# A change to a kernel

A Trainium2 kernel in raw Bass for eight cores. Each change is traced through the code before it is run; then its result is given, and at the end why.

## The inputs

From the reference program:

~~~python
kernel_name = 'mk_xattn_seq_d2_seqx_r8_3f70e7'
~~~

The reference program's inputs, by name, type and shape, before any split over the cores:

~~~text
x: float32 [32, 64, 256]
ctx_1024: float32 [32, 64, 128]
pos_1xS: int32 [1, 64]
mask_BxS_ik0: int32 [32, 64]
L0_xattn_W_mem: float32 [256, 128]
L0_xattn_W_gate: float32 [256, 512]
L0_xattn_b_gate: float32 [256]
L0_xattn_norm_w: float32 [256]
L1_xattn_ln_in_w: float32 [256]
L1_xattn_ln_post_attn_w: float32 [256]
L1_xattn_ln_post_cross_w: float32 [256]
L1_xattn_v_qkv: float32 [256, 768]
L1_xattn_l_qkv: float32 [256, 768]
L1_xattn_v_dense: float32 [256, 256]
L1_xattn_l_dense: float32 [256, 256]
L1_xattn_cq_w: float32 [256, 128]
L1_xattn_ckv_w: float32 [128, 256]
L1_xattn_cdense_w: float32 [128, 256]
L1_xattn_v_gate: float32 [256, 688]
L1_xattn_v_up: float32 [256, 688]
L1_xattn_v_down: float32 [688, 256]
L1_xattn_l_gate: float32 [256, 688]
L1_xattn_l_up: float32 [256, 688]
L1_xattn_l_down: float32 [688, 256]
~~~

## The kernel

This version passes the check below. Parts that the changes do not touch are left out, as marked.

~~~python
from contextlib import ExitStack
import concourse.bass as bass
from concourse import mybir
F32 = mybir.dt.float32
F32R = mybir.dt.float32r
I32 = mybir.dt.int32
ALU = mybir.AluOpType
ACT = mybir.ActivationFunctionType
AX_X = mybir.AxisListType.X
P = 128
B, S, D, C = 32, 64, 256, 128
CORES = 8
TOK = B * S // CORES
NT = TOK // P
KD = D // P
E = 2
HEADS = 16
HD, CHD = D // HEADS, C // HEADS
PAIRS = HEADS // 2
INNER = 688
FULL = INNER // P
LEFT = INNER - FULL * P
UNITS = FULL + 1
WIDE = 2 * P
PARTS = tuple(min(WIDE, INNER - at) for at in range(0, INNER, WIDE))
EPS = 1e-6
MASKED = -1e30
VB, CVB = 2 * HD + 2, 2 * CHD + 2
GU = 2 * INNER
QKV = 3 * D
STAGE = 8 * P
RING = 5
EPS_COL = D
AT_LN = P + S + 8
AT_TRIG = AT_LN + 3 * KD
AT_POS = AT_TRIG + 2 * HD
AT_MASK = AT_POS + S
FIXED = 5 * S
def build_program(nc, a, out):
    with ExitStack() as ctx:
        def sb(name, shape, dt=F32):
            return ctx.enter_context(nc.sbuf_tensor(name, shape, dt))
        def sem(name):
            return ctx.enter_context(nc.semaphore(name))
        def sems(name, n):
            return [sem(f"{name}{k}") for k in range(n)]
        qkv_hi, qkv_lo = sb("qkv_hi", [P, KD, E, QKV], F32R), sb("qkv_lo", [P, KD, E, QKV], F32R)
        gu_hi, gu_lo = sb("gu_hi", [P, KD * E * GU], F32R), sb("gu_lo", [P, KD * E * GU], F32R)
        down_hi, down_lo = sb("down_hi", [P, UNITS, E * D], F32R), sb("down_lo", [P, UNITS, E * D], F32R)
        stage = sb("stage", [P, RING, STAGE])
        w_late = sb("w_late", [P, 2 * C + KD * C + 2 * D])
        fixed = sb("fixed", [P, FIXED])
        dense_hi, dense_lo = sb("dense_hi", [P, KD, E * D], F32R), sb("dense_lo", [P, KD, E * D], F32R)
        with (nc.sbuf_tensor("xw", [P, KD * C + KD * TOK + TOK], F32) as xw,
              nc.sbuf_tensor("w_gate_x", [P, KD * D], F32) as w_gate_x,
              nc.sbuf_tensor("w_l0", [P, 2 * C + KD * D + 2 * D], F32) as w_l0,
              nc.sbuf_tensor("q0", [P, TOK], F32) as q0,
              nc.sbuf_tensor("p0", [P, 2, P], F32) as p0,
              nc.sbuf_tensor("am", [P, TOK], F32) as am,
              nc.sbuf_tensor("b_hi", [1, D], F32R) as b_hi,
              nc.sbuf_tensor("b_lo", [1, D], F32R) as b_lo,
              nc.sbuf_tensor("norm0", [P, D], F32) as norm0):
            pass
        h = sb("h", [P, NT, INNER])
        h_hi, h_lo = sb("h_hi", [P, UNITS, TOK], F32R), sb("h_lo", [P, UNITS, TOK], F32R)
        t_hi, t_lo = sb("t_hi", [P, KD, E, TOK], F32R), sb("t_lo", [P, KD, E, TOK], F32R)
        f = sb("f", [P, NT, D + 1])
        res = sb("res", [P, NT, D + 1])
        sm = sb("sm", [P, NT, 2, 512])
        v_tok = sb("v_tok", [P, NT, D])
        q_t = sb("q_t", [P, NT, 2, P])
        kblk = sb("kblk", [P, NT, 2, 2, P])
        vblk = sb("vblk", [P, NT, 2, PAIRS, VB])
        ckblk = sb("ckblk", [P, 4, TOK])
        cvblk = sb("cvblk", [P, NT, 2, PAIRS, CVB])
        ctx_n = sb("ctx_n", [P, NT, D])
        ctx_hi, ctx_lo = sb("ctx_hi", [P, NT, KD, P], F32R), sb("ctx_lo", [P, NT, KD, P], F32R)
        mi_hi, mi_lo = sb("mi_hi", [P, NT, D], F32R), sb("mi_lo", [P, NT, D], F32R)
        x2_t = sb("x2_t", [P, NT, KD, P])
        cq_t = sb("cq_t", [P, NT, P])
        cctx_n = sb("cctx_n", [P, NT, C])
        cctx_t = sb("cctx_t", [P, NT, P])
        y = sb("y", [P, NT, D])
        diag = sb("diag", [P, NT, E, P], F32R)
        ident, causal, consts = fixed[:, 0:P], fixed[:, P:P + S], fixed[:, P + S:P + S + 8]
        ln = fixed[:, AT_LN:AT_LN + 3 * KD].rearrange("p (n k) -> p n k", n=3)
        trig_tab = fixed[0:S, AT_TRIG:AT_TRIG + 2 * HD]
        pos_i = fixed[0:S, AT_POS:AT_POS + S].bitcast(I32)
        mask_in = fixed[:, AT_MASK:AT_MASK + 2 * NT].bitcast(I32).rearrange("p (n t) -> p n t", n=2)
        ident_r, minus_r, causal_r = sb("ident_r", [P, P], F32R), sb("minus_r", [P, P], F32R), sb("causal_r", [P, S], F32R)
        qkv_scale = sb("qkv_scale", [P, KD])
        b_row = sb("b_row", [1, D])
        ones_row = sb("ones_row", [1, P], F32R)
        mask_is1, pick, pick_half = sb("mask_is1", [P, 2, NT]), sb("pick", [P, E, NT]), sb("pick_half", [P, E, NT])
        pos_f, pos_neg = sb("pos_f", [S, S]), sb("pos_neg", [S, S])
        onehot = sb("onehot", [S, 2, S])
        trig, trig_s = sb("trig", [P, 2, HD]), sb("trig_s", [P, NT, 2, HD])
        top0, sum0 = sb("top0", [P, NT]), sb("sum0", [P, 2, NT])
        top = sb("top", [P, NT, 2, 8], F32R)
        inv = sb("inv", [P, NT, PAIRS, 2])
        mean_sq, rms = sb("mean_sq", [P, 4, NT]), sb("rms", [P, 4, NT])
        both, minus_half = sb("both", [P, NT]), sb("minus_half", [P, 1])
        idle = sb("idle", [P, 2 * P], F32R)
        ps = ctx.enter_context(nc.psum_tensor("ps", [P, 8, 512], F32))
        at_c = KD * C + KD * TOK
        w_mem, x_t = xw[:, 0:KD * C], xw[:, KD * C:at_c].rearrange("p (k n) -> p k n", k=KD)
        c_t, c_tok = xw[:, at_c:], w_l0[:, 0:2 * C].rearrange("p (b c) -> p b c", b=2)
        at_ctx = 2 * C + KD * D
        w_gate_m = w_l0[:, 2 * C:at_ctx]
        w_ctx = w_l0[:, at_ctx:]
        at_cq, at_cdense = 2 * C, 2 * C + KD * C
        w_ckv, w_cq = w_late[:, 0:2 * C], w_late[:, at_cq:at_cdense]
        w_cdense, ln_mlp = w_late[:, at_cdense:at_cdense + D], w_late[:, at_cdense + D:]
        def SC(t, c):
            return 4 * t + c
        def G(t):
            return 4 * t + 2
        def H(t):
            return 4 * t + 3
        def strip_bank(t, j):
            return (SC(t, 0), SC(t, 1), G(t), H(t))[j]
        def half_banks(t, c):
            return ps[:, strip_bank(t, 2 * c):strip_bank(t, 2 * c) + 2, 0:2 * P]
        def part_bank(t, j):
            return (SC(t, 0), SC(t, 1), G(t))[j]
        def turned_bank(t, j):
            return (H(t), SC(t, 0), SC(t, 1))[j]
        GM, TRIG, XT, Q0 = SC(0, 1), SC(0, 1), SC(1, 1), H(1)
        CK, CV = SC(0, 0), SC(0, 1)
        def tile(t):
            return slice(t * P, (t + 1) * P)
        def inner(n):
            return slice(0, P if n < FULL else LEFT)
        def blocks_of(j):
            return range(2 * j, 2 * j + (2 if j < len(PARTS) - 1 else UNITS - 2 * j))
        def gu_part(w, j, k, e):
            width = 2 * PARTS[j]
            at = KD * E * 2 * WIDE * j + (k * E + e) * width
            return w[:, at:at + width]
        chunks = [(a["w_qkv"][k, e], P, QKV, qkv_hi[:, k, e], qkv_lo[:, k, e]) for k in range(KD) for e in range(E)]
        DENSE_CHUNK = len(chunks)
        chunks += [(a["w_dense"], P, KD * E * D, dense_hi[:, :, :].rearrange("p k n -> p (k n)"),
                    dense_lo[:, :, :].rearrange("p k n -> p (k n)"))]
        GU_CHUNK = len(chunks)
        for j, width in enumerate(PARTS):
          for k in range(KD):
            at = KD * E * 2 * WIDE * j + k * E * 2 * width
            cols = slice(at, at + E * 2 * width)
            chunks.append((a["w_gu"][:, cols], P, cols.stop - cols.start, gu_hi[:, cols], gu_lo[:, cols]))
        DOWN_CHUNK = len(chunks)
        dh, dl = (w[:, 0:FULL].rearrange("p n c -> p (n c)") for w in (down_hi, down_lo))
        for n in range(0, FULL, 2):
            cols = slice(n * E * D, min(n + 2, FULL) * E * D)
            chunks.append((a["w_down"][:, cols], P, cols.stop - cols.start, dh[:, cols], dl[:, cols]))
        chunks.append((a["w_down_left"], LEFT, E * D, down_hi[0:LEFT, FULL], down_lo[0:LEFT, FULL]))
        def turn(n):
            return n // RING + 1
        def h_part(t, j):
            return h[:, t, j * WIDE:j * WIDE + PARTS[j]]
        def part_count(t, j):
            return t * len(PARTS) + j + 1
        def turned_parts(t, j):
            bank = ps[:, turned_bank(t, j), 0:2 * P].rearrange("p (n c) -> p n c", c=P)
            n = 2 * j
            if j < len(PARTS) - 1:
                return [(h_hi[:, n:n + 2, tile(t)], h_lo[:, n:n + 2, tile(t)], bank)]
            return [(h_hi[:, n, tile(t)], h_lo[:, n, tile(t)], bank[:, 0]),
                    (h_hi[0:LEFT, n + 1, tile(t)], h_lo[0:LEFT, n + 1, tile(t)], bank[0:LEFT, 1])]
        def down_chunk(n):
            return DOWN_CHUNK + (n // 2 if n < FULL else (FULL + 1) // 2)
        xw_in, fixed_in, gate_m_in, c_tok_in, gate_x_in, b_in, norm_in, late_in = (
            sem(n) for n in "xw_in fixed_in gate_m_in c_tok_in gate_x_in b_in norm_in late_in".split())
        stored = sem("stored")
        raw_in, w_hi_r, w_lo_r = (sems(n, RING) for n in "raw_in w_hi_r w_lo_r".split())
        zeroed, filled, scale_r, cq_w_r = sem("zeroed"), sem("filled"), sem("scale_r"), sem("cq_w_r")
        pos_done, trig_mm, trig_r, gm_mm, gm_r = (sem(n) for n in "pos_done trig_mm trig_r gm_mm gm_r".split())
        mask_set, is1, pick_v, picks, half_r, diag_r = (
            sem(n) for n in "mask_set is1 pick_v picks half_r diag_r".split())
        ck_mm, ck_r, cv_r = sem("ck_mm"), sem("ck_r"), sem("cv_r")
        idle_set, b_hi_r, b_lo_r = sem("idle_set"), sem("b_hi_r"), sem("b_lo_r")
        q0_mm, q0_r, sc0_mm, top0_r, low0_r, exp0_r, sum0_r, inv0_r, p0_r = (
            sem(n) for n in "q0_mm q0_r sc0_mm top0_r low0_r exp0_r sum0_r inv0_r p0_r".split())
        p0t_mm, p0t_r, am_mm, am_r, mcz_mm, tanh_r, gated, fused, g_r, xt_mm = (
            sem(n) for n in "p0t_mm p0t_r am_mm am_r mcz_mm tanh_r gated fused g_r xt_mm".split())
        sq_r, vsum_r, rms_r, x1_r = sems("sq_r", 4), sem("vsum_r"), sems("rms_r", 4), sem("x1_r")
        ft_mm, ft_hi, ft_lo, qk_mm, v_mm, v_r, vb_r = (
            sem(n) for n in "ft_mm ft_hi ft_lo qk_mm v_mm v_r vb_r".split())
        trigs_r, rope_parts, q_rope, k_rope, qt_mm, kt_mm, qt_r, kb_r = (
            sem(n) for n in "trigs_r rope_parts q_rope k_rope qt_mm kt_mm qt_r kb_r".split())
        s_mm, top_r, low_r, exp_r, pt_mm, pt_r = (sems(n, 2) for n in "s_mm top_r low_r exp_r pt_mm pt_r".split())
        pv_mm, inv_r, ctx_r = sems("pv_mm", 2), sems("inv_r", 2), sems("ctx_r", 2)
        ctxt_mm, ctx_hi_r, ctx_lo_r, dense_mm, x2_v, x2_r = (
            sem(n) for n in "ctxt_mm ctx_hi_r ctx_lo_r dense_mm x2_v x2_r".split())
        x2t_mm, x2t_r, cq_mm, cq_r = sem("x2t_mm"), sem("x2t_r"), sem("cq_mm"), sem("cq_r")
        cctxt_mm, cctxt_r, cd_mm, x3_r = sem("cctxt_mm"), sem("cctxt_r"), sem("cd_mm"), sem("x3_r")
        mi_r, mi_hi_r, mi_lo_r, mit_hi_mm, mit_lo_mm, mit_hi_r, mit_lo_r = (
            sem(n) for n in "mi_r mi_hi_r mi_lo_r mit_hi_mm mit_lo_mm mit_hi_r mit_lo_r".split())
        gu_mm, ht_mm, th_r, tg_r, h_r, h_hi_r, h_lo_r, down_mm, y_v, y_r = (
            sem(n) for n in "gu_mm ht_mm th_r tg_r h_r h_hi_r h_lo_r down_mm y_v y_r".split())
        def f32(ap):
            return ap.bitcast(F32)
        block = ctx.enter_context(nc.Block())
        @block.sync
        def _(sp):
            def load_chunk(n):
                src, rows, cols = chunks[n][:3]
                if n >= RING:
                    sp.wait_ge(w_lo_r[n % RING], turn(n - RING))
                sp.dma_start(stage[0:rows, n % RING, 0:cols], src).then_inc(raw_in[n % RING], 16)
            sp.dma_start(xw[:, :], a["xw"]).then_inc(xw_in, 16)
            sp.dma_start(fixed[:, :], a["fixed"]).then_inc(fixed_in, 16)
            sp.dma_start(w_l0[:, 2 * C:at_ctx + D], a["w_gate_m"]).then_inc(gate_m_in, 16)
            sp.dma_start(w_l0[:, 0:2 * C], a["c_tok"]).then_inc(c_tok_in, 16)
            sp.dma_start(w_gate_x[:, :], a["w_gate_x"]).then_inc(gate_x_in, 16)
            sp.dma_start(b_row[:, :], a["b_gate"]).then_inc(b_in, 16)
            load_chunk(0)
# ... lines 217 to 224 left out
                sp.wait_ge(y_r, t + 1)
                sp.dma_start(out[t], y[:, t, :]).then_inc(stored, 16)
            sp.wait_ge(stored, 16 * NT)
        @block.scalar
        def _(act):
            def copy(out_, in_, scale=1.0):
                return act.activation(out_, in_, ACT.Copy, scale=scale)
            def split_chunk(n):
                _, rows, cols, hi, _ = chunks[n]
                act.wait_ge(raw_in[n % RING], 16 * turn(n))
                copy(hi, stage[0:rows, n % RING, 0:cols]).then_inc(w_hi_r[n % RING], 1)
            def squares(n, t):
                return (sm[:, t, 0, :], sm[:, t, 1, :], kblk[:, t].rearrange("p m e n -> p (m e n)"),
                        vblk[:, t].rearrange("p b h c -> p (b h c)"))[n]
            def mean_square(n, t, x, width):
                act.activation(squares(n, t)[:, 0:width], x[:, t, 0:width],
                               ACT.Square, scale=float(D) ** -0.5,
                               accum_out=mean_sq[:, n, t:t + 1]).then_inc(sq_r[n], 1)
            def ck_blocks():
                act.wait_ge(ck_mm, 1)
                for m in range(4):
                    last = copy(ckblk[:, m, :], ps[:, CK, 0:TOK], consts[:, 2 + m:3 + m])
                last.then_inc(ck_r, 1)
            def q0_out(t):
                act.wait_ge(q0_mm, 1)
                copy(q0[:, tile(t)], ps[:, Q0, tile(t)], float(D) ** -0.5).then_inc(q0_r, 1)
            def bias_high():
                act.wait_ge(b_in, 16)
                copy(b_hi[:, :], b_row[:, :]).then_inc(b_hi_r, 1)
            def exp0(t):
                act.wait_ge(low0_r, t + 1)
                p = p0[:, 0, t * S:(t + 1) * S]
                act.activation(p, p, ACT.Exp).then_inc(exp0_r, 1)
            def gm_out():
                act.wait_ge(gm_mm, 1)
                copy(w_ctx[:, D:2 * D], ps[:, GM, 0:D]).then_inc(gm_r, 1)
            def p0_t_out(t):
                act.wait_ge(p0t_mm, t + 1)
                r = slice(64 * t, 64 * t + 64)
                copy(p0[r, 1, :], ps[r, SC(t, 0), 0:P]).then_inc(p0t_r, 1)
            def am_out(t):
                act.wait_ge(am_mm, t + 1)
                copy(am[:, tile(t)], ps[:, H(t), 0:P]).then_inc(am_r, 1)
            def trig_out():
                act.wait_ge(trig_mm, 1)
                copy(trig[:, :, :], ps[:, TRIG, 0:2 * HD]).then_inc(trig_r, 1)
            def mask_tables():
                act.wait_ge(fixed_in, 16)
                copy(ident_r[:, :], ident)
                copy(minus_r[:, :], ident, -1.0)
                copy(causal_r[:, :], causal).then_inc(mask_set, 1)
            def diagonals(t):
                act.wait_ge(picks, 1)
                for e in range(E):
                    last = copy(diag[:, t, e, :], ident, pick[:, e, t:t + 1])
                last.then_inc(diag_r, 1)
            def gate(t):
                act.wait_ge(mcz_mm, t + 1)
                act.activation(f[:, t, 0:D], ps[:, G(t), D:2 * D], ACT.Tanh, scale=0.5).then_inc(tanh_r, 1)
            def squares_f(t):
                act.wait_ge(fused, t + 1)
                mean_square(0, t, f, D + 1)
            def squares_g(t):
                act.wait_ge(g_r, t + 1)
                mean_square(1, t, res, D)
            def split_ft(t):
                act.wait_ge(ft_mm, t + 1)
                act.wait_ge(scale_r, 1)
                for k in range(KD):
                    copy(t_hi[:, k, :, tile(t)], ps[:, H(t), k * E * P:(k + 1) * E * P].rearrange("p (e n) -> p e n", e=E),
                         qkv_scale[:, k:k + 1]).then_inc(ft_hi, 1)
            def trig_scale(t):
                act.wait_ge(rms_r[1], t + 1)
                if t == 0:
                    act.wait_ge(trig_r, 1)
                copy(trig_s[:, t], trig[:, :, :], rms[:, 1, t:t + 1]).then_inc(trigs_r, 1)
            def residual(t):
                act.wait_ge(rms_r[0], t + 1)
                copy(res[:, t, 0:D], res[:, t, 0:D], rms[:, 0, t:t + 1]).then_inc(x1_r, 1)
            def values_out(t):
                act.wait_ge(v_mm, t + 1)
                act.wait_ge(rms_r[1], t + 1)
                copy(v_tok[:, t, :], ps[:, H(t), 0:D], rms[:, 1, t:t + 1]).then_inc(v_r, 1)
            def fill_vblk(t):
                act.wait_ge(v_r, t + 1)
                v = v_tok[:, t, :].rearrange("p (h e c) -> p h e c", h=PAIRS, e=2)
                for b in range(2):
                    for e in range(2):
                        last = copy(vblk[64 * e:64 * e + 64, t, b, :, e * HD:(e + 1) * HD], v[64 * b:64 * b + 64, :, e, :])
                last.then_inc(vb_r, 1)
            def q_out(t):
                act.wait_ge(qt_mm, t + 1)
                copy(q_t[:, t, :, :], ps[:, G(t), 0:2 * P]).then_inc(qt_r, 1)
            def probs(t, k, c):
                act.wait_ge(low_r[k], 2 * t + c + 1)
                if k == 1:
                    act.wait_ge(rms_r[2], t + 1)
                act.activation(sm[:, t, c, :].rearrange("p (j n) -> p j n", j=2), half_banks(t, c), ACT.Exp, scale=float(HD) ** -0.5 if k == 0 else rms[:, 2, t:t + 1]
                               ).then_inc(exp_r[k], 1)
            def probs_t_out(t, k, c):
                act.wait_ge(pt_mm[k], 2 * t + c + 1)
                copy(sm[:, t, c, :], ps[:, SC(t, c), :]).then_inc(pt_r[k], 1)
            def ctx_t_out(t):
                act.wait_ge(ctxt_mm, t + 1)
                copy(ctx_hi[:, t], ps[:, G(t), 0:D].rearrange("p (k n) -> p k n", k=KD)).then_inc(ctx_hi_r, 1)
            def squares_x2(t):
                act.wait_ge(x2_r, t + 1)
                mean_square(2, t, res, D + 1)
            def x2_t_out(t):
                act.wait_ge(x2t_mm, t + 1)
                copy(x2_t[:, t], ps[:, G(t), 0:D]).then_inc(x2t_r, 1)
            def cq_out(t):
                act.wait_ge(cq_mm, t + 1)
                copy(cq_t[:, t, :], ps[:, G(t), 2 * P:3 * P], float(CHD) ** -0.5).then_inc(cq_r, 1)
            def cctx_t_out(t):
                act.wait_ge(cctxt_mm, t + 1)
                copy(cctx_t[:, t, :], ps[:, G(t), 3 * P:4 * P]).then_inc(cctxt_r, 1)
            def squares_x3(t):
                act.wait_ge(x3_r, t + 1)
                mean_square(3, t, res, D + 1)
            def mi_high(t):
                act.wait_ge(mi_r, t + 1)
                act.wait_ge(rms_r[3], t + 1)
                copy(mi_hi[:, t, :], f[:, t, 0:D], rms[:, 3, t:t + 1]).then_inc(mi_hi_r, 1)
            def mi_high_out(t):
                act.wait_ge(mit_hi_mm, t + 1)
                copy(t_hi[:, :, :, tile(t)], ps[:, G(t), :].rearrange("p (k e n) -> p k e n", k=KD, e=E)
                     ).then_inc(mit_hi_r, 1)
            def tanh_part(t, j):
                act.wait_ge(gu_mm, part_count(t, j))
                act.activation(h_part(t, j), ps[:, part_bank(t, j), 0:PARTS[j]], ACT.Tanh, scale=0.5).then_inc(th_r, 1)
            def split_h(t, j):
                act.wait_ge(ht_mm, part_count(t, j))
                for hi, _, turned in turned_parts(t, j):
                    last = copy(hi, turned)
                last.then_inc(h_hi_r, 1)
            act.preload_act_table(ACT.Exp)
            q0_out(0)
            q0_out(1)
            bias_high()
            exp0(0)
            exp0(1)
            diagonals(0)
            diagonals(1)
            gm_out()
            p0_t_out(0)
            p0_t_out(1)
            am_out(0)
            am_out(1)
            split_chunk(1)
            gate(0)
            trig_out()
            gate(1)
            split_chunk(2)
            split_ft(0)
            squares_f(0)
            squares_g(0)
            split_ft(1)
            squares_f(1)
            squares_g(1)
            mask_tables()
            trig_scale(0)
            values_out(0)
            fill_vblk(0)
            trig_scale(1)
            q_out(0)
# ... lines 391 to 452 left out
        def _(dve):
            def split_hi(n):
                _, rows, cols, hi, _ = chunks[n]
                dve.wait_ge(raw_in[n % RING], 16 * turn(n))
                dve.tensor_copy(hi, stage[0:rows, n % RING, 0:cols]).then_inc(w_hi_r[n % RING], 1)
            def split_lo(n):
                _, rows, cols, hi, lo = chunks[n]
                dve.wait_ge(w_hi_r[n % RING], turn(n))
                dve.tensor_tensor(lo, stage[0:rows, n % RING, 0:cols], f32(hi), ALU.subtract).then_inc(w_lo_r[n % RING], 1)
            def lo_part(out_, full, hi_part):
                return dve.tensor_tensor(out_, full, f32(hi_part), ALU.subtract)
            def weighted_sum(out_, in0, factor, in1):
                return dve.scalar_tensor_tensor(out=out_, in0=in0, scalar=factor, in1=in1, op0=ALU.mult, op1=ALU.add)
            def idle_zeros():
                dve.memset(f32(idle[:, :]), 0.0).then_inc(idle_set, 1)
            def fixed_columns():
                for x in (f, res):
                    dve.memset(x[:, :, EPS_COL:EPS_COL + 1], (EPS * D) ** 0.5)
                dve.memset(f32(ones_row[:, :]), 1.0).then_inc(zeroed, 1)
            def ones_in_blocks():
                dve.wait_ge(zeroed, 2)
                for e in range(2):
                    dve.memset(vblk[64 * e:64 * e + 64, :, :, :, 2 * HD + e:2 * HD + e + 1], 1.0)
                    last = dve.memset(cvblk[64 * e:64 * e + 64, :, :, :, 2 * CHD + e:2 * CHD + e + 1], 1.0)
                last.then_inc(filled, 1)
            def less_top0(t):
                src, p, highest = ps[:, SC(t, 0), 0:S], p0[:, 0, t * S:(t + 1) * S], top0[:, t:t + 1]
                dve.wait_ge(sc0_mm, t + 1)
                dve.tensor_reduce(highest, src, AX_X, ALU.max).then_inc(top0_r, 1)
                dve.wait_ge(top0_r, t + 1)
                dve.tensor_tensor(p, src, highest.to_broadcast([P, S]), ALU.subtract).then_inc(low0_r, 1)
            def shares0(t):
                p, total, inverse = p0[:, 0, t * S:(t + 1) * S], sum0[:, 0, t:t + 1], sum0[:, 1, t:t + 1]
                dve.wait_ge(exp0_r, t + 1)
                dve.tensor_reduce(total, p, AX_X, ALU.add).then_inc(sum0_r, 1)
                dve.wait_ge(sum0_r, t + 1)
                dve.reciprocal(inverse, total).then_inc(inv0_r, 1)
                dve.wait_ge(inv0_r, t + 1)
                dve.tensor_tensor(p, p, inverse.to_broadcast([P, S]), ALU.mult).then_inc(p0_r, 1)
            def mask_bits():
                dve.wait_ge(fixed_in, 16)
                dve.tensor_scalar(mask_is1[:, :, :], mask_in, 1.0, None, ALU.is_equal).then_inc(is1, 1)
            def pick_first():
                dve.wait_ge(is1, 1)
                dve.scalar_tensor_tensor(out=pick[:, 0, :], in0=mask_is1[:, 0, :], scalar=consts[:, 6:7],
                                         in1=mask_is1[:, 1, :], op0=ALU.mult, op1=ALU.mult).then_inc(pick_v, 1)
            def pick_second():
                dve.wait_ge(pick_v, 1)
                dve.tensor_scalar(pick[:, 1, :], pick[:, 0, :], -1.0, 1.0, ALU.mult, ALU.add).then_inc(picks, 1)
            def picks_half():
                dve.wait_ge(picks, 1)
                dve.tensor_scalar(pick_half[:, :, :], pick[:, :, :], 0.5, None, ALU.mult).then_inc(half_r, 1)
            def bias_low():
                dve.wait_ge(b_hi_r, 1)
                lo_part(b_lo[:, :], b_row[:, :], b_hi[:, :]).then_inc(b_lo_r, 1)
            def positions():
                dve.wait_ge(fixed_in, 16)
                dve.tensor_copy(pos_f[:, :], pos_i).then_inc(pos_done, 1)
                dve.wait_ge(pos_done, 1)
                dve.tensor_scalar(pos_neg[:, :], pos_f[:, :], 0.0, float(S), ALU.is_lt, ALU.mult).then_inc(pos_done, 1)
                dve.wait_ge(pos_done, 2)
                dve.tensor_tensor(pos_f[:, :], pos_f[:, :], pos_neg[:, :], ALU.add).then_inc(pos_done, 1)
                dve.wait_ge(pos_done, 3)
                dve.tensor_scalar(pos_f[:, :], pos_f[:, :], 0.0, float(S - 1), ALU.max, ALU.min).then_inc(pos_done, 1)
                dve.wait_ge(pos_done, 4)
                dve.tensor_scalar(onehot[:, :, :], pos_f[:, :].unsqueeze(1).to_broadcast([S, 2, S]),
                                  consts[0:S, 7:8], None, ALU.is_equal).then_inc(pos_done, 1)
            def fuse(t):
                x = f[:, t, 0:D]
                dve.wait_ge(tanh_r, t + 1)
                dve.scalar_tensor_tensor(out=x, in0=x, scalar=1.0, in1=ps[:, G(t), 0:D],
                                         op0=ALU.add, op1=ALU.mult).then_inc(gated, 1)
                dve.wait_ge(gated, t + 1)
                dve.wait_ge(xt_mm, 1)
                weighted_sum(x, x, 0.5, ps[:, XT, t * D:(t + 1) * D]).then_inc(fused, 1)
            def weigh(t):
                dve.wait_ge(fused, t + 1)
                dve.wait_ge(norm_in, 16)
                dve.tensor_tensor(res[:, t, 0:D], f[:, t, 0:D], norm0[:, :], ALU.mult).then_inc(g_r, 1)
            def split_ft(t):
                dve.wait_ge(ft_hi, KD * (t + 1))
                for k in range(KD):
                    dve.scalar_tensor_tensor(
                        out=t_lo[:, k, :, tile(t)], in0=ps[:, H(t), k * E * P:(k + 1) * E * P].rearrange("p (e n) -> p e n", e=E),
                        scalar=qkv_scale[:, k:k + 1], in1=f32(t_hi[:, k, :, tile(t)]), op0=ALU.mult, op1=ALU.subtract
                    ).then_inc(ft_lo, 1)
            def rotary(t, part):
                dve.wait_ge(trigs_r, t + 1)
                dve.wait_ge(qk_mm, t + 1)
                cols = slice(part * D, (part + 1) * D)
                ra, rb, qk = sm[:, t, 0, cols], ps[:, SC(t, part), 0:D], ps[:, G(t), cols]
                dve.tensor_tensor(ra.rearrange("p (h c) -> p h c", c=HD), qk.rearrange("p (h c) -> p h c", c=HD),
# ... lines 545 to 553 left out
            def k_out(t):
                dve.wait_ge(kt_mm, t + 1)
                k = ps[:, H(t), D:2 * D].rearrange("p (m n) -> p m n", m=2)
                dve.tensor_tensor(kblk[:, t], k.unsqueeze(2).to_broadcast([P, 2, 2, P]),
                                  consts[:, 0:2].unsqueeze(1).unsqueeze(3).to_broadcast([P, 2, 2, P]), ALU.mult).then_inc(kb_r, 1)
            def highest(t, k, c):
                dve.wait_ge(s_mm[k], 2 * t + c + 1)
                dve.tensor_reduce(top[:, t, c, :].rearrange("p (j g) -> p j g", j=2),
                                  half_banks(t, c).rearrange("p j (g s) -> p j g s", s=S), AX_X, ALU.max).then_inc(top_r[k], 1)
# ... lines 563 to 573 left out
            def cv_blocks():
                dve.wait_ge(ck_mm, 1)
                cv = ps[:, CV, 0:TOK].rearrange("p (t h e c) -> p t h e c", t=NT, h=PAIRS, e=2)
                for b in range(2):
                    for e in range(2):
                        last = dve.tensor_copy(cvblk[64 * e:64 * e + 64, :, b, :, e * CHD:(e + 1) * CHD],
                                    cv[64 * b:64 * b + 64, :, :, e, :])
                last.then_inc(cv_r, 1)
            def ctx_t_low(t):
                dve.wait_ge(ctx_hi_r, t + 1)
                lo_part(ctx_lo[:, t], ps[:, G(t), 0:D].rearrange("p (k n) -> p k n", k=KD), ctx_hi[:, t]).then_inc(ctx_lo_r, 1)
            def add_dense(t):
                dve.wait_ge(x1_r, t + 1)
                dve.wait_ge(dense_mm, t + 1)
                dve.wait_ge(picks, 1)
                weighted_sum(res[:, t, 0:D], ps[:, H(t), 0:D], pick[:, 0, t:t + 1], res[:, t, 0:D]).then_inc(x2_v, 1)
                dve.wait_ge(x2_v, t + 1)
                weighted_sum(res[:, t, 0:D], ps[:, H(t), D:2 * D], pick[:, 1, t:t + 1], res[:, t, 0:D]).then_inc(x2_r, 1)
            def x3_weigh(t):
                dve.wait_ge(x3_r, t + 1)
                dve.wait_ge(late_in, 16)
                dve.tensor_tensor(f[:, t, 0:D], res[:, t, 0:D], ln_mlp, ALU.mult).then_inc(mi_r, 1)
            def add_cross(t):
                dve.wait_ge(cd_mm, t + 1)
                dve.tensor_tensor(res[:, t, 0:D], ps[:, H(t), 0:D], res[:, t, 0:D], ALU.add).then_inc(x3_r, 1)
            def mi_low(t):
                dve.wait_ge(mi_hi_r, t + 1)
                dve.scalar_tensor_tensor(out=mi_lo[:, t, :], in0=f[:, t, 0:D], scalar=rms[:, 3, t:t + 1],
                                         in1=f32(mi_hi[:, t, :]), op0=ALU.mult, op1=ALU.subtract).then_inc(mi_lo_r, 1)
            def mi_low_out(t):
                dve.wait_ge(mit_lo_mm, t + 1)
                dve.tensor_copy(t_lo[:, :, :, tile(t)], ps[:, H(t), :].rearrange("p (k e n) -> p k e n", k=KD, e=E)
                                ).then_inc(mit_lo_r, 1)
            def mlp(t, j):
                x, width, bank = h_part(t, j), PARTS[j], ps[:, part_bank(t, j), :]
                dve.wait_ge(th_r, part_count(t, j))
                dve.scalar_tensor_tensor(out=x, in0=x, scalar=1.0, in1=bank[:, 0:width],
                                         op0=ALU.add, op1=ALU.mult).then_inc(tg_r, 1)
                dve.wait_ge(tg_r, part_count(t, j))
                dve.tensor_tensor(x, x, bank[:, width:2 * width], ALU.mult).then_inc(h_r, 1)
            def h_low(t, j):
                dve.wait_ge(h_hi_r, part_count(t, j))
                for hi, lo, turned in turned_parts(t, j):
                    last = lo_part(lo, turned, hi)
                last.then_inc(h_lo_r, 1)
            def result(t):
                dve.wait_ge(half_r, 1)
                dve.wait_ge(down_mm, t + 1)
                weighted_sum(res[:, t, 0:D], ps[:, H(t), 0:D], pick_half[:, 0, t:t + 1], res[:, t, 0:D]).then_inc(y_v, 1)
                dve.wait_ge(y_v, t + 1)
                second = ps[:, H(t), D:2 * D]
                if t == NT - 1:
                    second = ps[:, G(t), 0:D]
                    dve.wait_ge(down_mm, t + 2)
                weighted_sum(y[:, t, :], second, pick_half[:, 1, t:t + 1], res[:, t, 0:D]).then_inc(y_r, 1)
            idle_zeros()
            fixed_columns()
            ones_in_blocks()
            less_top0(0)
            mask_bits()
            pick_first()
            less_top0(1)
            shares0(0)
            pick_second()
            shares0(1)
            picks_half()
            bias_low()
            positions()
            split_hi(0)
            split_lo(0)
            split_lo(1)
            fuse(0)
            weigh(0)
            fuse(1)
            split_hi(3)
            split_ft(0)
            weigh(1)
            split_ft(1)
            rotary(0, 1)
            rotary(0, 0)
            k_out(0)
            rotary(1, 1)
            rotary(1, 0)
            highest(0, 0, 0)
            highest(0, 0, 1)
# ... lines 659 to 698 left out
            def split_lo(n):
                _, rows, cols, hi, lo = chunks[n]
                pool.wait_ge(w_hi_r[n % RING], turn(n))
                pool.tensor_tensor(lo, stage[0:rows, n % RING, 0:cols], f32(hi), ALU.subtract).then_inc(w_lo_r[n % RING], 1)
            def root(n, t):
                pool.wait_ge(sq_r[n], t + 1)
                pool.tensor_tensor(rms[:, n, t:t + 1], mean_sq[:, n, t:t + 1], minus_half[:, :], ALU.pow
                                   ).then_inc(rms_r[n], 1)
            def root_both(t):
                pool.wait_ge(sq_r[0], t + 1)
                pool.wait_ge(sq_r[1], t + 1)
                pool.tensor_scalar(both[:, t:t + 1], mean_sq[:, 0, t:t + 1], EPS, mean_sq[:, 1, t:t + 1],
                                   ALU.mult, ALU.add).then_inc(vsum_r, 1)
                pool.wait_ge(vsum_r, t + 1)
                pool.tensor_tensor(rms[:, 1, t:t + 1], both[:, t:t + 1], minus_half[:, :], ALU.pow
                                   ).then_inc(rms_r[1], 1)
            def zero_blocks():
                pool.memset(minus_half[:, :], -0.5)
                pool.memset(vblk[:, :, :, :, :], 0.0)
                pool.memset(cvblk[:, :, :, :, :], 0.0).then_inc(zeroed, 1)
            def qkv_scales():
                pool.wait_ge(fixed_in, 16)
                pool.tensor_tensor(qkv_scale[:, :], ln[:, 0, :], ln[:, 2, :], ALU.mult).then_inc(scale_r, 1)
            def cross_q_weights():
                pool.wait_ge(late_in, 16)
                for k in range(KD):
                    last = pool.tensor_tensor(w_cq[:, k * C:(k + 1) * C], w_cq[:, k * C:(k + 1) * C],
                                              ln[:, 1, k:k + 1].to_broadcast([P, C]), ALU.mult)
                last.then_inc(cq_w_r, 1)
# ... lines 728 to 752 left out
        def _(pe):
            def mm(o, lhs, rhs, start=True, stop=True):
                return pe.matmul(o, lhs, rhs, start=start, stop=stop, skip_group_check=True)
            def product(o, lh, ll, rh, rl, start=False, stop=False):
                mm(o, lh, rh, start, False)
                mm(o, lh, rl, False, False)
                return mm(o, ll, rh, False, stop)
            def keep_warm(n, bank):
                for _ in range(n):
                    mm(ps[:, bank, 0:2 * P], idle[:, 0:P], idle[:, :])
            def idle_product(bank):
                mm(ps[:, bank, 0:2 * P], idle[:, 0:P], idle[:, :])
            def warm_start():
                idle_product(H(0))
            def warm_gate():
                pe.wait_ge(p0t_r, 1)
                idle_product(SC(0, 0))
            def warm_keys(t):
                pe.wait_ge(v_r, t + 1)
                idle_product(H(t))
            def warm_half(t, k):
                pe.wait_ge(exp_r[k], 2 * t + 1)
                idle_product(SC(t, 1))
            def warm_probs(t, k):
                pe.wait_ge(exp_r[k], 2 * t + 2)
                idle_product(G(t))
            def warm_dense(t):
                pe.wait_ge(ctx_lo_r, t + 1)
                idle_product(G(t))
            def warm_cross(t):
                pe.wait_ge(x2_r, t + 1)
                idle_product(H(t))
            def warm_norm():
                pe.wait_ge(pt_r[1], 1)
                idle_product(SC(0, 0))
            def gate_bias(t):
                pe.wait_ge(zeroed, 2)
                pe.wait_ge(b_lo_r, 1)
                for part in (b_hi, b_lo):
                    mm(ps[:, G(t), D:2 * D], ones_row[:, :], part[:, :], False, False)
            def q0_product():
                pe.wait_ge(xw_in, 16)
                for k in range(KD):
                    last = mm(ps[:, Q0, 0:TOK], w_mem[:, k * C:(k + 1) * C], x_t[:, k, :], k == 0, k == KD - 1)
                last.then_inc(q0_mm, 1)
            def gm_product():
                pe.wait_ge(gate_m_in, 16)
                for k in range(KD):
                    last = mm(ps[:, GM, 0:D], w_mem[:, k * C:(k + 1) * C], w_gate_m[:, k * D:(k + 1) * D], k == 0, k == KD - 1)
                last.then_inc(gm_mm, 1)
            def trig_product():
                pe.wait_ge(pos_done, 5)
                pe.wait_ge(gm_r, 1)
                mm(ps[:, TRIG, 0:2 * HD], onehot[:, :, :], trig_tab).then_inc(trig_mm, 1)
            def gate_x(t, k):
                pe.wait_ge(gate_x_in, 16)
                z = ps[:, G(t), D:2 * D]
                mm(z, x_t[:, k, tile(t)], w_gate_x[:, k * D:(k + 1) * D], k == 0, False)
            def x_tokens():
                pe.wait_ge(xw_in, 16)
                pe.wait_ge(fixed_in, 16)
                for t in range(NT):
                    for k in range(KD):
                        at = (t * KD + k) * P
                        last = pe.transpose(ps[:, XT, at:at + P], x_t[:, k, tile(t)], ident)
                last.then_inc(xt_mm, 1)
            def scores0(t):
                pe.wait_ge(q0_r, t + 1)
                for b in range(2):
                    c = slice(t * P + b * S, t * P + (b + 1) * S)
                    last = mm(ps[64 * b:64 * b + 64, SC(t, 0), 0:S], q0[:, c], c_t[:, c])
                last.then_inc(sc0_mm, 1)
            def probs0_t(t):
                pe.wait_ge(p0_r, t + 1)
                pe.wait_ge(fixed_in, 16)
                r = slice(64 * t, 64 * t + 64)
                p = p0[:, 0, t * S:(t + 1) * S]
                if t == 0:
                    last = pe.transpose(ps[r, SC(t, 0), 0:P], p, ident)
                else:
                    last = mm(ps[r, SC(t, 0), 0:P], p, ident)
                last.then_inc(p0t_mm, 1)
            def attend0(t):
                pe.wait_ge(p0t_r, t + 1)
                pe.wait_ge(c_tok_in, 16)
                if t == NT - 1:
                    pe.wait_ge(q0_r, NT)
                r = slice(64 * t, 64 * t + 64)
                for b in range(2):
                    last = mm(ps[:, H(t), b * S:(b + 1) * S], c_tok[r, b, :], p0[r, 1, b * S:(b + 1) * S])
                last.then_inc(am_mm, 1)
            def context_gate(t):
                pe.wait_ge(gm_r, 1)
                pe.wait_ge(am_r, t + 1)
                pe.wait_ge(gate_m_in, 16)
                mm(ps[:, G(t), :], am[:, tile(t)], w_ctx, False, True).then_inc(mcz_mm, 1)
            def ctx_kv():
                pe.wait_ge(late_in, 16)
                pe.wait_ge(pv_mm[0], 1)
                mm(ps[:, CK, 0:TOK], w_ckv[:, 0:C], c_t)
                for t in range(NT):
                    last = mm(ps[:, CV, t * P:(t + 1) * P], c_t[:, tile(t)], w_ckv[:, C:2 * C])
                last.then_inc(ck_mm, 1)
            def fused_t(t):
                pe.wait_ge(fused, t + 1)
                pe.wait_ge(diag_r, t + 1)
                for k in range(KD):
                    last = mm(ps[:, H(t), k * E * P:(k + 1) * E * P], f[:, t, k * P:(k + 1) * P], f32(diag[:, t]))
                last.then_inc(ft_mm, 1)
            def qkv_high(t, k):
                pe.wait_ge(ft_hi, KD * t + k + 1)
                for e in range(E):
                    pe.wait_ge(w_lo_r[(k * E + e) % RING], turn(k * E + e))
                    mm(ps[:, G(t), :], t_hi[:, k, e, tile(t)], qkv_hi[:, k, e, 0:2 * D], k + e == 0, False)
                    mm(ps[:, G(t), :], t_hi[:, k, e, tile(t)], qkv_lo[:, k, e, 0:2 * D], False, False)
            def qkv_low(t):
                for k in range(KD):
                    pe.wait_ge(ft_lo, KD * t + k + 1)
                    for e in range(E):
                        last = mm(ps[:, G(t), :], t_lo[:, k, e, tile(t)], qkv_hi[:, k, e, 0:2 * D], False, k + e == KD + E - 2)
                last.then_inc(qk_mm, 1)
            def qkv_values(t):
                pe.wait_ge(ft_lo, KD * (t + 1))
                w = slice(2 * D, 3 * D)
                for k in range(KD):
                    for e in range(E):
                        last = product(ps[:, H(t), 0:D], t_hi[:, k, e, tile(t)], t_lo[:, k, e, tile(t)], qkv_hi[:, k, e, w],
                                       qkv_lo[:, k, e, w], k + e == 0, k + e == KD + E - 2)
                last.then_inc(v_mm, 1)
            def mask(t, idle_products=0):
                if t == 0:
                    pe.wait_ge(mask_set, 1)
                    pe.wait_ge(am_r, 1)
                keep_warm(idle_products, SC(t, 0))
                pe.wait_ge(q_rope, t + 1)
                pe.wait_ge(k_rope, t + 1)
                causal_rows(t, 0)
            def causal_rows(t, c):
                for j in range(2 * c, 2 * c + 2):
                    mm(ps[:, strip_bank(t, j), 0:2 * P], ident_r[:, :],
                       causal_r[:, :].unsqueeze(1).to_broadcast([P, 4, S]), True, False)
            def keys_t(t, idle_products=0):
                pe.wait_ge(v_r, t + 1)
                keep_warm(idle_products, H(t))
                pe.wait_ge(k_rope, t + 1)
                for i in range(2, 4):
                    last = pe.transpose(ps[:, H(t), i * P:(i + 1) * P], sm[:, t, 0, i * P:(i + 1) * P], ident)
                last.then_inc(kt_mm, 1)
            def queries_t(t):
                pe.wait_ge(q_rope, t + 1)
                for i in range(2):
                    last = pe.transpose(ps[:, G(t), i * P:(i + 1) * P], sm[:, t, 0, i * P:(i + 1) * P], ident)
                last.then_inc(qt_mm, 1)
            def scores(t):
                pe.wait_ge(qt_r, t + 1)
                pe.wait_ge(kb_r, t + 1)
                causal_rows(t, 1)
                for m in range(2):
                    for j in range(4):
                        for b in range(2):
                            r, s = slice(32 * j, 32 * j + 32), slice(b * S, (b + 1) * S)
                            last = mm(ps[64 * b:64 * b + 64, strip_bank(t, j), m * P:(m + 1) * P], q_t[r, t, m, s],
                                      kblk[r, t, m, :, s], False, True)
                        if m == 1 and j % 2 == 1:
                            last.then_inc(s_mm[0], 1)
            def cross_scores(t):
                pe.wait_ge(cq_r, t + 1)
                pe.wait_ge(ck_r, 1)
                pe.wait_ge(cv_r, 1)
                for j in range(4):
                    for b in range(2):
                        r, s = slice(32 * j, 32 * j + 32), slice(b * S, (b + 1) * S)
                        last = mm(ps[64 * b:64 * b + 64, strip_bank(t, j), 0:2 * P], cq_t[r, t, s],
                                  ckblk[r, :, t * P + b * S:t * P + (b + 1) * S])
                    if j % 2 == 1:
                        last.then_inc(s_mm[1], 1)
            def less_top(t, k, c):
                pe.wait_ge(top_r[k], 2 * t + c + 1)
                for j in range(2):
                    last = mm(ps[:, strip_bank(t, 2 * c + j), 0:2 * P], minus_r[:, :],
                              top[:, t, c, 4 * j:4 * j + 4].unsqueeze(2).to_broadcast([P, 4, S]), False, True)
                last.then_inc(low_r[k], 1)
            def probs_t(t, k, c):
                pe.wait_ge(exp_r[k], 2 * t + c + 1)
                for i in range(4):
                    last = pe.transpose(ps[:, SC(t, c), i * P:(i + 1) * P], sm[:, t, c, i * P:(i + 1) * P], ident)
                last.then_inc(pt_mm[k], 1)
# ... lines 940 to 957 left out
            def context_t(t):
                pe.wait_ge(ctx_r[0], t + 1)
                for k in range(KD):
                    last = pe.transpose(ps[:, G(t), k * P:(k + 1) * P], ctx_n[:, t, k * P:(k + 1) * P], ident)
                last.then_inc(ctxt_mm, 1)
            def dense(t):
                pe.wait_ge(w_lo_r[DENSE_CHUNK % RING], turn(DENSE_CHUNK))
                pe.wait_ge(ctx_hi_r, t + 1)
                for k in range(KD):
                    mm(ps[:, H(t), :], ctx_hi[:, t, k, :], dense_hi[:, k, :], k == 0, False)
                    mm(ps[:, H(t), :], ctx_hi[:, t, k, :], dense_lo[:, k, :], False, False)
                pe.wait_ge(ctx_lo_r, t + 1)
                for k in range(KD):
                    last = mm(ps[:, H(t), :], ctx_lo[:, t, k, :], dense_hi[:, k, :], False, k == KD - 1)
                last.then_inc(dense_mm, 1)
            def cross_input_t(t):
                pe.wait_ge(x2_r, t + 1)
                for k in range(KD):
                    last = pe.transpose(ps[:, G(t), k * P:(k + 1) * P], res[:, t, k * P:(k + 1) * P], ident)
                last.then_inc(x2t_mm, 1)
            def cross_q(t):
                pe.wait_ge(x2t_r, t + 1)
                pe.wait_ge(cq_w_r, 1)
                for k in range(KD):
                    last = mm(ps[:, G(t), 2 * P:3 * P], w_cq[:, k * C:(k + 1) * C], x2_t[:, t, k, :], k == 0, k == KD - 1)
                last.then_inc(cq_mm, 1)
            def cross_context_t(t):
                pe.wait_ge(ctx_r[1], t + 1)
                pe.transpose(ps[:, G(t), 3 * P:4 * P], cctx_n[:, t, :], ident).then_inc(cctxt_mm, 1)
            def cross_dense(t):
                pe.wait_ge(cctxt_r, t + 1)
                mm(ps[:, H(t), 0:D], cctx_t[:, t, :], w_cdense).then_inc(cd_mm, 1)
            def mlp_input_t(t):
                pe.wait_ge(mi_hi_r, t + 1)
                for k in range(KD):
                    last = mm(ps[:, G(t), k * E * P:(k + 1) * E * P], mi_hi[:, t, k * P:(k + 1) * P], diag[:, t])
                last.then_inc(mit_hi_mm, 1)
                pe.wait_ge(mi_lo_r, t + 1)
                pe.wait_ge(x3_r, t + 1)
                for k in range(KD):
                    last = mm(ps[:, H(t), k * E * P:(k + 1) * E * P], mi_lo[:, t, k * P:(k + 1) * P], diag[:, t])
                last.then_inc(mit_lo_mm, 1)
            def gate_up(t, j):
                pe.wait_ge(mit_hi_r, t + 1)
                o = ps[:, part_bank(t, j), 0:2 * PARTS[j]]
                for k in range(KD):
                    n = GU_CHUNK + KD * j + k
                    pe.wait_ge(w_lo_r[n % RING], turn(n))
                    for e in range(E):
                        mm(o, t_hi[:, k, e, tile(t)], gu_part(gu_hi, j, k, e), k + e == 0, False)
                        mm(o, t_hi[:, k, e, tile(t)], gu_part(gu_lo, j, k, e), False, False)
                pe.wait_ge(mit_lo_r, t + 1)
                for k in range(KD):
                    for e in range(E):
                        last = mm(o, t_lo[:, k, e, tile(t)], gu_part(gu_hi, j, k, e), False, k + e == KD + E - 2)
                last.then_inc(gu_mm, 1)
            def turn_h(t, j):
                pe.wait_ge(h_r, part_count(t, j))
                for n in blocks_of(j):
                    r = inner(n)
                    width, at = r.stop, (n - 2 * j) * P
                    last = pe.transpose(ps[0:width, turned_bank(t, j), at:at + P], h[:, t, n * P:n * P + width], ident)
                last.then_inc(ht_mm, 1)
            def down(t):
                parts = [(H(t), slice(0, E * D))] if t < NT - 1 else [(H(t), slice(0, D)), (G(t), slice(D, E * D))]
                for bank, cols in parts:
                    for n in range(UNITS):
                        if t == 0:
                            pe.wait_ge(w_lo_r[down_chunk(n) % RING], turn(down_chunk(n)))
                        if bank == H(t) and n % 2 == 0:
                            pe.wait_ge(h_lo_r, part_count(t, n // 2))
                        r = inner(n)
                        last = product(ps[:, bank, 0:cols.stop - cols.start], h_hi[r, n, tile(t)], h_lo[r, n, tile(t)],
                                       down_hi[r, n, cols], down_lo[r, n, cols], n == 0, n == UNITS - 1)
                    last.then_inc(down_mm, 1)
            pe.wait_ge(idle_set, 1)
# ... lines 1034 to 1233 left out
def kernel(**inputs):
    import numpy as np
    import concourse.bacc as bacc
    from concourse.bass_utils import run_bass_kernel_spmd as run
    v = {n: np.ascontiguousarray(x) for n, x in inputs.items()}
    def by_k(w):
        return w.reshape(-1, P, w.shape[1]).transpose(1, 0, 2).reshape(P, -1)
    x, cx = v["x"].reshape(CORES, TOK, D), v["ctx_1024"].reshape(CORES, TOK, C)
    x_t = x.transpose(0, 2, 1).reshape(CORES, KD, P, TOK).transpose(0, 2, 1, 3).reshape(CORES, P, KD * TOK)
    w_mem = np.broadcast_to(by_k(v["L0_xattn_W_mem"]), (CORES, P, KD * C))
    ctx_tok = cx.reshape(CORES, NT, 2, S, C).transpose(0, 1, 3, 2, 4).reshape(CORES, P, 2 * C)
    types = v["mask_BxS_ik0"].reshape(-1)
    split = {
        "xw": np.concatenate([w_mem, x_t, cx.transpose(0, 2, 1)], axis=2),
        "c_tok": ctx_tok,
    }
# ... lines 1250 to 1283 left out
    mask = np.stack([types, np.roll(types, -1)]).reshape(2, CORES, NT, P).transpose(1, 3, 0, 2)
    tables = np.broadcast_to(fixed, (CORES, P, FIXED)).copy()
    tables[:, :, AT_MASK:AT_MASK + 2 * NT] = np.ascontiguousarray(mask.astype(np.int32)).view(np.float32).reshape(CORES, P, 2 * NT)
    split["fixed"] = tables
    shared = {
        "w_gate_x": by_k(wg[:D]), "w_gate_m": w_gate_m, "norm": np.broadcast_to(v["L0_xattn_norm_w"], (P, D)), "w_late": w_late, "w_dense": w_dense, "w_qkv": w_qkv, "w_gu": w_gu, "w_down": by_k(downs[:FULL * P]),
        "w_down_left": downs[FULL * P:], "b_gate": v["L0_xattn_b_gate"].reshape(1, D),
    }
    shared = {n: np.ascontiguousarray(x) for n, x in shared.items()}
    per_core = [{n: np.ascontiguousarray(x[c]) for n, x in split.items()} for c in range(CORES)]
    nc = bacc.Bacc("TRN2", target_bir_lowering=False, num_devices=1)
    a = {n: nc.dram_tensor(f"in_{n}", x.shape, mybir.dt.from_np(x.dtype), kind="ExternalInput").ap()
         for n, x in {**shared, **per_core[0]}.items()}
    out = nc.dram_tensor("out_y", (NT, P, D), F32, kind="ExternalOutput").ap()
# ... lines 1298 to 1302 left out
~~~

## The check

Each version is built for the chip and then run in the instruction-level simulator with its race detector on. The run must end, and the outputs must be finite and agree with the reference within bounds. A version can fail by a data race, a semaphore race, a deadlock, NaN or inf, wrong values, a read of memory that it has not written, or a refusal by the build. The simulator fills memory that was never written with NaN and refuses most reads of bytes that still belong to an earlier tile.

## Change 1, to the kernel above

~~~diff
--- before.py
+++ after.py
@@ -102,6 +102,9 @@
         both, minus_half = sb("both", [P, NT]), sb("minus_half", [P, 1])
         idle = sb("idle", [P, 2 * P], F32R)
         ps = ctx.enter_context(nc.psum_tensor("ps", [P, 8, 512], F32))
+        early = down_lo[:, 0:4, :].rearrange("p u n -> p (u n)")
+        gx_hi, gx_lo = early[:, 0:KD * D], early[:, KD * D:2 * KD * D]
+        x_hi, x_lo = (early[:, n * KD * TOK:(n + 1) * KD * TOK].rearrange("p (k n) -> p k n", k=KD) for n in (2, 3))
         at_c = KD * C + KD * TOK
         w_mem, x_t = xw[:, 0:KD * C], xw[:, KD * C:at_c].rearrange("p (k n) -> p k n", k=KD)
         c_t, c_tok = xw[:, at_c:], w_l0[:, 0:2 * C].rearrange("p (b c) -> p b c", b=2)
@@ -177,6 +180,7 @@
         mask_set, is1, pick_v, picks, half_r, diag_r = (
             sem(n) for n in "mask_set is1 pick_v picks half_r diag_r".split())
         ck_mm, ck_r, cv_r = sem("ck_mm"), sem("ck_r"), sem("cv_r")
+        x_hi_r, x_lo_r, gx_hi_r, gx_lo_r = (sem(n) for n in "x_hi_r x_lo_r gx_hi_r gx_lo_r".split())
         idle_set, b_hi_r, b_lo_r = sem("idle_set"), sem("b_hi_r"), sem("b_lo_r")
         q0_mm, q0_r, sc0_mm, top0_r, low0_r, exp0_r, sum0_r, inv0_r, p0_r = (
             sem(n) for n in "q0_mm q0_r sc0_mm top0_r low0_r exp0_r sum0_r inv0_r p0_r".split())
@@ -248,6 +252,12 @@
             def q0_out(t):
                 act.wait_ge(q0_mm, 1)
                 copy(q0[:, tile(t)], ps[:, Q0, tile(t)], float(D) ** -0.5).then_inc(q0_r, 1)
+            def x_high():
+                act.wait_ge(xw_in, 16)
+                copy(x_hi[:, :, :], x_t).then_inc(x_hi_r, 1)
+            def gate_x_high():
+                act.wait_ge(gate_x_in, 16)
+                copy(gx_hi[:, :], w_gate_x[:, :]).then_inc(gx_hi_r, 1)
             def bias_high():
                 act.wait_ge(b_in, 16)
                 copy(b_hi[:, :], b_row[:, :]).then_inc(b_hi_r, 1)
@@ -361,6 +371,8 @@
             act.preload_act_table(ACT.Exp)
             q0_out(0)
             q0_out(1)
+            x_high()
+            gate_x_high()
             bias_high()
             exp0(0)
             exp0(1)
@@ -502,6 +514,12 @@
             def picks_half():
                 dve.wait_ge(picks, 1)
                 dve.tensor_scalar(pick_half[:, :, :], pick[:, :, :], 0.5, None, ALU.mult).then_inc(half_r, 1)
+            def x_low():
+                dve.wait_ge(x_hi_r, 1)
+                lo_part(x_lo[:, :, :], x_t, x_hi[:, :, :]).then_inc(x_lo_r, 1)
+            def gate_x_low():
+                dve.wait_ge(gx_hi_r, 1)
+                lo_part(gx_lo[:, :], w_gate_x[:, :], gx_hi[:, :]).then_inc(gx_lo_r, 1)
             def bias_low():
                 dve.wait_ge(b_hi_r, 1)
                 lo_part(b_lo[:, :], b_row[:, :], b_hi[:, :]).then_inc(b_lo_r, 1)
@@ -629,6 +647,8 @@
             idle_zeros()
             fixed_columns()
             ones_in_blocks()
+            x_low()
+            gate_x_low()
             less_top0(0)
             mask_bits()
             pick_first()
@@ -805,9 +825,10 @@
                 pe.wait_ge(gm_r, 1)
                 mm(ps[:, TRIG, 0:2 * HD], onehot[:, :, :], trig_tab).then_inc(trig_mm, 1)
             def gate_x(t, k):
-                pe.wait_ge(gate_x_in, 16)
-                z = ps[:, G(t), D:2 * D]
-                mm(z, x_t[:, k, tile(t)], w_gate_x[:, k * D:(k + 1) * D], k == 0, False)
+                pe.wait_ge(x_lo_r, 1)
+                pe.wait_ge(gx_lo_r, 1)
+                n = slice(k * D, (k + 1) * D)
+                product(ps[:, G(t), D:2 * D], x_hi[:, k, tile(t)], x_lo[:, k, tile(t)], gx_hi[:, n], gx_lo[:, n], k == 0)
             def x_tokens():
                 pe.wait_ge(xw_in, 16)
                 pe.wait_ge(fixed_in, 16)
~~~

### Trace

1. The hunks, in order.
 - Views: `early` flattens `down_lo[:, 0:4, :]`. `gx_hi`, `gx_lo`, `x_hi` and `x_lo` are cut from it.
 - Four semaphores: `x_hi_r`, `x_lo_r`, `gx_hi_r`, `gx_lo_r`.
 - ScalarE: `x_high` and `gate_x_high` are defined, then called after `q0_out(1)` and before `bias_high()`.
 - VectorE: `x_low` and `gate_x_low` are defined, then called after `ones_in_blocks()` and before `less_top0(0)`.
 - TensorE: `gate_x` loses its `gate_x_in` wait, waits on both low semaphores, and issues `product` into `ps[:, G(t), D:2*D]`.

2. Shapes. INNER = 688, so FULL = 5, LEFT = 48, UNITS = 6. `down_lo` is [128, 6, 512], and four units give 2048 columns. KD*D = 512 and KD*TOK = 2*256 = 512. The views are `gx_hi` 0:512, `gx_lo` 512:1024, `x_hi` 1024:1536 and `x_lo` 1536:2048. They are disjoint and the last ends exactly at 2048. `x_hi` is [128, 2, 256], the shape of `x_t`; `gx_hi` matches `w_gate_x` [128, 512]. No SBUF is added.

3. Are the operands legal? Every view is F32R. `copy(x_hi[:, :, :], x_t)` and `lo_part` write F32R from F32 sources in SBUF, and `f32(hi_part)` bitcasts the high part for reading, the same pattern as `split_lo` on a flattened view of `down_hi`. All operands start at partition 0, so the two-input hang conditions for VectorE in the Trainium skill's page on VectorE perf modes do not arise for the two subtractions. `product` is given stationary [128, 128] and moving [128, 256], both F32R, and its 256 fp32 outputs fit in one bank.

4. Arithmetic. The argument order is `product(o, lh, ll, rh, rl, start, stop)`. It gives x_hi*gx_hi + x_hi*gx_lo + x_lo*gx_hi, so only low times low is dropped. For k=0 the weight columns are 0:256 and for k=1 they are 256:512, as before. `t` selects tokens 0:128 or 128:256. The values match the old full product to a small remainder.

5. Does the group still accumulate? At k=0 only the first of three matmuls has start; the other two, and all three at k=1, pass False. The Trainium skill's PSUM page says a start matmul clears the bits of the whole 2 KiB bank on the quadrants written. That is one clear per bank G(t), at the same place as before. Bias and `context_gate` still use start False, so columns 0:D are overwritten and D:2D are added to. Default `stop=False` agrees with the old False. This closes.

6. Are the bytes written before they are read? ScalarE waits `xw_in` 16, writes `x_hi`, and increments `x_hi_r` to 1. VectorE waits `x_hi_r` 1, reads `x_t` and `x_hi`, writes `x_lo`, and increments `x_lo_r`. TensorE waits `x_lo_r` 1, which transitively covers `x_hi`. The weights follow the same chain: `gate_x_in` 16, `gx_hi_r` 1, `gx_lo_r` 1. Each semaphore has one increment for the whole run and each is waited at 1, so no wait can be met by a different increment. VectorE learns of the input DMAs through ScalarE. All 2048 columns are filled before `gate_x` reads.

7. Is there a cycle? ScalarE reaches `x_high` after `q0_out(1)`, which needs `q0_mm`. TensorE gets that from `q0_product`, which waits `xw_in`, behind the initial `idle_set` from VectorE's first call. VectorE's `ones_in_blocks` waits `zeroed` 2, needing GpSimd's `zero_blocks`, which itself has no wait. Next `x_low` needs `x_high`, and `gate_x_low` needs the fifth DMA, which SP issues without a wait. Nothing in this path needs `gate_x`. A cycle would need `gate_x` ahead of `q0_product` on TensorE. TensorE's call order is left out. In the printed design `q0_product` needs only the first DMA and `gate_x` the fifth, which favours `q0_product` first but does not prove it.

8. Are the down weights written over the borrowed bytes too soon? `chunks` has four qkv entries, dense at 4, six gate/up entries 5..10, then down at 11, 12, 13 and the left part at 14. Chunk 11 writes `down_lo` units 0,1 and chunk 12 units 2,3; these are the borrowed ones. Their low parts follow `w_hi_r` and so their loads. The ring is 5: `load_chunk(7)` waits `w_lo_r[2]` for chunk 2, whose high part is ScalarE's `split_chunk(2)`, called after `gate(0)` and `gate(1)`.

9. `gate(1)` waits `mcz_mm` 2, incremented by `context_gate(1)` on TensorE. Since `gate_x` at k=0 starts the bank, it must precede `context_gate` in a version that computes right values, and matmuls complete in program order. With chunks loaded in ascending order on SP (part of those calls is left out), loads 11 and 12 are issued after 7, so their low writes come after every `gate_x` read, whichever engine does them. The earlier `x_lo`, `gx_lo` writes are covered by the same chain through `x_lo_r` and `gx_lo_r`. The question closes on `act.wait_ge(mcz_mm, t + 1)` with the ring wait.

10. Overlap of the early buffers. The `with ... pass` block releases `xw`, `w_gate_x` and others, so `h`, `h_hi` and `h_lo` reuse them. `xw` takes columns 0:1024 and `w_gate_x` 1024:1536; `h` takes 1376 and `h_hi` the next 1536. New readers are ScalarE and VectorE. The rewriters, `tanh_part` and `split_h` on ScalarE, run behind `gu_mm` and `ht_mm`. TensorE got past `gx_lo_r` long before that, so VectorE's reads are ordered first. ScalarE's `gate_x_in` wait orders the DMA write as well, replacing the one removed from TensorE.

11. Neighbours. The buffers `p0` and `b_hi` are untouched. The new copies use no PSUM, so no bank meets a second engine. The named semaphores rise from 138 to 142, below the 256 on the core, of which some are reserved. `ACT.Copy` was already in use after the preload.

12. Weighing. No printed line yields a fault. The riskiest new access is the reuse of `down_lo` units 0 to 3, closed by the chain of `w_lo_r` for chunk 2, `split_chunk(2)` after `gate(1)`, and `mcz_mm`. The remaining doubt is the unprinted order of calls on TensorE and SP. The forecast is a pass.

Verdict before the run: it passes the check (chance of passing: 88 in 100).

### Result

The version passed the check.

## Why change 1 passed

A near version failed with a data race:

~~~text
RaceCondition: Single-core race (core 0)
READ(norm0) without proper synchronization with prior op WRITE(t_lo) which is DVE instruction #41, but this READ is only synchronized with DVE instructions through #38.
[cut]
~~~

From that version to this one:

~~~diff
--- before.py
+++ after.py
@@ -54,8 +54,4 @@
         with (nc.sbuf_tensor("xw", [P, KD * C + KD * TOK + TOK], F32) as xw,
               nc.sbuf_tensor("w_gate_x", [P, KD * D], F32) as w_gate_x,
-              nc.sbuf_tensor("gx_hi", [P, KD * D], F32R) as gx_hi,
-              nc.sbuf_tensor("gx_lo", [P, KD * D], F32R) as gx_lo,
-              nc.sbuf_tensor("x_hi", [P, KD, TOK], F32R) as x_hi,
-              nc.sbuf_tensor("x_lo", [P, KD, TOK], F32R) as x_lo,
               nc.sbuf_tensor("w_l0", [P, 2 * C + KD * D + 2 * D], F32) as w_l0,
               nc.sbuf_tensor("q0", [P, TOK], F32) as q0,
@@ -107,4 +103,7 @@
         idle = sb("idle", [P, 2 * P], F32R)
         ps = ctx.enter_context(nc.psum_tensor("ps", [P, 8, 512], F32))
+        early = down_lo[:, 0:4, :].rearrange("p u n -> p (u n)")
+        gx_hi, gx_lo = early[:, 0:KD * D], early[:, KD * D:2 * KD * D]
+        x_hi, x_lo = (early[:, n * KD * TOK:(n + 1) * KD * TOK].rearrange("p (k n) -> p k n", k=KD) for n in (2, 3))
         at_c = KD * C + KD * TOK
         w_mem, x_t = xw[:, 0:KD * C], xw[:, KD * C:at_c].rearrange("p (k n) -> p k n", k=KD)
~~~

The four early operands could most easily have broken the address layout. `norm0` and the other buffers of the `with ... pass` block are released, and later buffers are laid over them. Counted in 4-byte columns, the passing block puts `norm0` at 4096:4352. After it come `h` 0:1376, `h_hi` 1376:2912, `h_lo` 2912:4448, `t_hi` 4448:5472 and `t_lo` 5472:6496, so `norm0` lies under `h_lo`, which is first written in the MLP.

The near version declared the four buffers, 2048 columns, inside the block ahead of `norm0`. That moved it to 6144:6400, inside `t_lo`. VectorE calls `split_ft(0)` before `weigh(1)`, and the k=1, e=1, tile 0 write of `t_lo` covers 6240:6368. `weigh(1)` then reads `norm0`. Counted from 1 in VectorE's printed calls, #38 is the second instruction of `fuse(1)`, which `weigh(1)` waits for through `fused`, and #41 is the k=1 write of `split_ft(0)`. That is the pair in the message.

The passing line `early = down_lo[:, 0:4, :]...` leaves the block unchanged. The borrowed bytes are rewritten only by chunks 11 and 12. Chunk 7's load waits for chunk 2's low half, whose high half follows `gate(1)` on ScalarE; that wait on `mcz_mm` comes after the `gate_x` products. The rule is read from the code's layout and the message: a VectorE read of shared bytes after a VectorE write of them needs an ordering wait or an explicit drain between the two, even though both are on one engine. Here a wait on #41 alone would not have repaired the near version, because that write replaces part of `norm0` before `weigh(1)` reads it.

On a chip. No chip run of this version is shown, and a pass in the simulator leaves that open.

The trace in hindsight. The forecast was right. Steps 8 and 9 decided it, with the ring and `mcz_mm` chain for `down_lo`; they rest partly on left-out TensorE and SP calls.

Step 10 is false in naming "The rewriters, `tanh_part` and `split_h` on ScalarE": `mlp` on VectorE also writes `h`. Step 10 examined the overlays of `xw` and `w_gate_x` but not `norm0`, whose place the near version broke.

The recount holds: 2048 borrowed columns, chunks 11 and 12, semaphores 138 to 142. The pass settles the doubt in step 7 about a cycle, and, for the simulator, the order doubted in step 9.

To carry over. When new buffers join a released block whose space later buffers reuse, recompute the offset of every buffer behind them and see which later writer now covers it. When they borrow a live buffer instead, trace its first real write back to the last borrowed read.
